# A change to a kernel

A Trainium2 kernel in Tile for eight cores. Each change is traced through the code before it is run; then its result is given, and at the end why.

## The inputs

From the reference program:

~~~python
kernel_name = 'mk_seq_postln_d1_jaxref_r8_d99791'
_drawn_inputs = setup_float32
def setup_float32(seed: int=0):
    np.random.seed(seed)
    _w = jnp.asarray
    def _L0_attn_setup():
        import jax, jax.numpy as jnp
        import numpy as np
        D_MODEL = 128
        N_HEADS = 16
        HEAD_DIM = D_MODEL // N_HEADS
        SCALE = HEAD_DIM ** (-0.5)
        MIN_VAL = jnp.finfo(jnp.float32).min
        def _split_heads(y):
            B, T, _ = y.shape
            return y.reshape(B, T, N_HEADS, HEAD_DIM).transpose(0, 2, 1, 3)
        key = jax.random.key(0)
        ks = jax.random.split(key, 7)
        B, T = (1, 256)
        s = D_MODEL ** (-0.5)
        return {'x': jax.random.normal(ks[0], (B, T, D_MODEL), dtype=jnp.float32), 'Wq': jax.random.normal(ks[1], (D_MODEL, D_MODEL), dtype=jnp.float32) * s, 'Wk1': jax.random.normal(ks[2], (D_MODEL, D_MODEL), dtype=jnp.float32) * s, 'Wk2': jax.random.normal(ks[3], (D_MODEL, D_MODEL), dtype=jnp.float32) * s, 'Wv': jax.random.normal(ks[4], (D_MODEL, D_MODEL), dtype=jnp.float32) * s, 'Wo': jax.random.normal(ks[5], (D_MODEL, D_MODEL), dtype=jnp.float32) * s, 'lambda_logit': jnp.zeros((N_HEADS,), dtype=jnp.float32)}
    _L0_attn_in = _L0_attn_setup()
    def _L0_ffn_setup():
        import jax, jax.numpy as jnp
        import numpy as np
        E = 8
        K = 2
        D = 128
        H = 4 * D
        EPS = 1e-05
        TEMP = 1.5
        key = jax.random.key(0)
        ks = jax.random.split(key, 6)
        B, T = (2, 256)
        x = jax.random.normal(ks[0], (B, T, D), dtype=jnp.float32)
        gamma = jnp.ones((D,), dtype=jnp.float32)
        beta = jnp.zeros((D,), dtype=jnp.float32)
        router_w = jax.random.normal(ks[1], (E, D), dtype=jnp.float32) * 0.02
        W1 = jax.random.normal(ks[2], (E, D, H), dtype=jnp.float32) * 0.02
        W2 = jax.random.normal(ks[3], (E, H, D), dtype=jnp.float32) * 0.02
        return {'x': x, 'gamma': gamma, 'beta': beta, 'router_w': router_w, 'W1': W1, 'W2': W2}
    _L0_ffn_in = _L0_ffn_setup()
    _d = {'L0_attn_x': _L0_attn_in['x'], 'L0_attn_Wq': _L0_attn_in['Wq'], 'L0_attn_Wk1': _L0_attn_in['Wk1'], 'L0_attn_Wk2': _L0_attn_in['Wk2'], 'L0_attn_Wv': _L0_attn_in['Wv'], 'L0_attn_Wo': _L0_attn_in['Wo'], 'L0_attn_lambda_logit': _L0_attn_in['lambda_logit'], 'L0_ffn_gamma': _L0_ffn_in['gamma'], 'L0_ffn_beta': _L0_ffn_in['beta'], 'L0_ffn_router_w': _L0_ffn_in['router_w'], 'L0_ffn_W1': _L0_ffn_in['W1'], 'L0_ffn_W2': _L0_ffn_in['W2']}
    _x0 = _d['L0_attn_x']
    _d['L0_attn_x'] = jax.random.normal(jax.random.fold_in(jax.random.key(0), 1), (8, 512, 128), dtype=_x0.dtype)
    del _x0
    return _d
def setup_float32(seed=0):
    import zlib
    import numpy as np
    out = dict(_drawn_inputs(seed))
    spreads = {'L0_attn_lambda_logit': (0.0, 0.8), 'L0_ffn_gamma': (1.0, 0.6), 'L0_ffn_beta': (0.0, 0.8)}
    factors = {'L0_ffn_router_w': 8.0, 'L0_ffn_W1': 8.0, 'L0_ffn_W2': 8.0}
    for name, (base, spread) in spreads.items():
        noise = np.random.default_rng([zlib.crc32(name.encode()), seed]).standard_normal(out[name].shape)
        drawn = base * np.exp(spread * noise) if base else spread * noise
        out[name] = jnp.asarray(drawn.astype(out[name].dtype))
    for name, factor in factors.items():
        out[name] = (out[name] * factor).astype(out[name].dtype)
    return out
def setup_inputs():
    return {k: jnp.asarray(v).astype(jnp.bfloat16) for k, v in setup_float32(0).items()}
~~~

## The kernel

This version passes the check below. Parts that the changes do not touch are left out, as marked.

~~~python
import concourse.bass as bass
import concourse.tile as tile
from concourse import mybir
from concourse.libnrt import PhysicalAddress, logical_to_physical_core_id
from concourse.kernels.custom_comms.operand import get_peer_info
F32 = mybir.dt.float32
BF = mybir.dt.bfloat16
FH = mybir.dt.float16
ALU = mybir.AluOpType
ACT = mybir.ActivationFunctionType
ET = mybir.EngineType
AX = mybir.AxisListType
SCALE = 8 ** -0.5
EPS = 1e-5
VC = 9
class Plan:
    SYNC = 0.1
    def __init__(self, pools):
        self.pools, self.tasks, self.order, self.tail = dict(pools), {}, [], {}
    def add(self, name, eng, dur, deps, fn, alloc=None, free=(), lat=0.0, prio=None):
        assert name not in self.tasks, name
        self.tasks[name] = dict(
            eng=eng, dur=dur, deps=[d for d in deps if d in self.tasks], fn=fn, alloc=alloc, free=free,
            lat=lat, prio=prio)
        missing = [d for d in deps if d not in self.tasks]
        assert not missing, (name, missing)
    def solve(self):
        tasks = self.tasks
        names = list(tasks)
        after = {n: [] for n in names}
        for n in names:
            for d in tasks[n]["deps"]:
                after[d].append(n)
        rank = {}
        for n in reversed(names):
            t = tasks[n]
            rank[n] = t["dur"] + t["lat"] + max(
                [rank[m] + self.SYNC for m in after[n]] + [self.tail.get(n, 0.0)])
        for n in names:
            if tasks[n]["prio"] is not None:
                rank[n] = tasks[n]["prio"]
        free_at = {p: [0.0] * k for p, k in self.pools.items()}
        idle = {}
        done, start = {}, {}
        waiting = set(names)
        index = {n: k for k, n in enumerate(names)}
        while waiting:
            best = None
            for n in waiting:
                t = tasks[n]
                if any(d not in done for d in t["deps"]):
                    continue
                at = idle.get(t["eng"], 0.0)
                for d in t["deps"]:
                    same = tasks[d]["eng"] == t["eng"]
                    at = max(at, done[d] + (0.03 if same else self.SYNC))
# ... lines 57 to 76 left out
        return max(done.values())
    def emit(self):
        self.solve()
        for n in self.order:
            self.tasks[n]["fn"]()
def input_shard_spec():
    return {"L0_attn_x": (("core_a", "core_b", "hbm"), None, None)}
def kernel(tc, ins, outs):
# ... lines 85 to 87 left out
    with (
# ... lines 89 to 91 left out
        tc.tile_pool(name="dram", bufs=1, space=bass.MemoryType.DRAM) as dp,
        tc.psum_pool(name="psS", bufs=2) as psS,
        tc.psum_pool(name="psU", bufs=4) as psU,
    ):
        xs = cp.tile([128, 4, 128], BF, name="xs")
        wraw = cp.tile([128, 5, 128], BF, name="wraw")
        lamr = cp.tile([128, 16], BF, name="lamr")
        gb = cp.tile([128, 2], BF, name="gb")
        rwr = cp.tile([8, 128], BF, name="rwr")
        w1 = cp.tile([128, 8, 512], BF, name="w1")
        w2 = cp.tile([128, 8, 4, 128], BF, name="w2")
        warm = cp.tile([128, 1], F32, name="warm")
        ident = cp.tile([128, 128], BF, name="ident")
        qm = cp.tile([128, 16], F32, name="qm")
        ones = cp.tile([128, 128], BF, name="ones")
        va = cp.tile([128, 4, 16, VC], FH, name="va")
        identh = cp.tile([128, 128], FH, name="identh")
        identf = cp.tile([128, 128], F32, name="identf")
        phalf = cp.tile([128, 2], F32, name="phalf")
        mhalf = cp.tile([128, 2], F32, name="mhalf")
        xT = cp.tile([128, 512], BF, name="xT")
        wT = cp.tile([128, 5, 128], BF, name="wT")
        k1T = cp.tile([128, 512], FH, name="k1T")
        k2T = cp.tile([128, 512], FH, name="k2T")
        qT = cp.tile([128, 16, 512], FH, name="qT")
        qf = cp.tile([128, 512], FH, name="qf")
        lam = cp.tile([128, 16], F32, name="lam")
        rwT = cp.tile([128, 8], F32, name="rwT")
        gbf = cp.tile([128, 2], F32, name="gbf")
        def load_w(n, k, eng):
            eng.dma_start(out=wraw[:, n, :], in_=ins["L0_attn_" + k][:, :])
# ... lines 123 to 156 left out
        wu = psU.tile([128, 128], F32, name="wu", tag="U")
        for _ in range(16):
            nc.tensor.matmul(wu[:], ones[:], ones[:], start=True, stop=True)
        pt = psU.tile([128, 4, 128], BF, name="pt", tag="U")
# ... lines 161 to 163 left out
        def transpose_w(lo, hi):
            pw = psU.tile([128, hi - lo, 128], BF, name="pw", tag="U")
            for n in range(lo, hi):
                nc.tensor.transpose(pw[:, n - lo, :], wraw[:, n, :], ident[:])
            return pw
        pw = transpose_w(0, 3)
        nc.scalar.copy(wT[:, 0:3, :], pw[:])
        pk1 = psS.tile([128, 512], F32, name="pk1", tag="S")
        pq = psS.tile([128, 512], F32, name="pq", tag="S")
        nc.tensor.matmul(pk1[:], wT[:, 1, :], xT[:], start=True, stop=True)
        nc.tensor.matmul(pq[:], wT[:, 0, :], xT[:], start=True, stop=True)
        pk2 = psU.tile([128, 512], F32, name="pk2", tag="U")
# ... lines 176 to 181 left out
        kT = (k1T, k2T)
        E, CB, US, CF, O16, NUM, TT, FL, DS = {}, {}, {}, {}, {}, {}, {}, {}, {}
        for hf in range(2):
            US[hf] = cp.tile([128, 16, 2, 2, VC], F32, name=f"us{hf}")
            CF[hf] = cp.tile([128, 2, 16], BF, name=f"cf{hf}")
            DS[hf] = cp.tile([128, 16, 2], F32, name=f"ds{hf}")
            O16[hf] = cp.tile([128, 2, 16, 8], FH, name=f"o16{hf}")
            NUM[hf] = cp.tile([128, 16, 2, 8], F32, name=f"num{hf}")
            TT[hf] = cp.tile([128, 16, 2], F32, name=f"tt{hf}")
            FL[hf] = cp.tile([128, 16, 2], F32, name=f"fl{hf}")
        def z_of(hf, h0, h1, m):
            return US[hf][:, h0:h1, :, m, 8]
        def c_of(hf, h0, h1):
            return CF[hf][:, :, h0:h1].rearrange("p b h -> p h b")
        def nf_of(hf):
            return 1 if hf == 0 else 3
        def col(hf, j, qb):
            nf = nf_of(hf)
            return j * 256 + qb * 128 if j < nf else nf * 256
        def add_group(P, hf, h0, n, prev, direct, pool_a, pool_b):
# ... lines 202 to 209 left out
            def scores(i, m):
                if m not in g:
                    g[m] = ep.tile(
                        [128, n, wid], BF, name=f"e{m}{n}_{hf}",
                        bufs=sum(1 for z in groups if z[0] == hf and z[2] == n))
                s = psS.tile([128, 1024], F32, name="s", tag="S")
# ... lines 216 to 224 left out
            def exps(i, m):
                w = w0 + 128
                sv = g["s", i, m][:].rearrange("p (a c) -> p a c", a=step)
                nc.scalar.activation(g[m][:, i : i + step, 0:w], sv[:, :, 0:w], ACT.Exp, scale=SCALE)
            def select(i, m):
                a0 = (nf - 1) * 256
                dv = g[m][:, i : i + step, a0 : a0 + 512].rearrange(
                    "p h (t c) -> p h t c", c=256)[:, :, :, 0:128]
                nc.gpsimd.affine_select(
                    out=dv, in_=dv, pattern=[[0, step], [0, 2], [1, 128]], compare_op=ALU.is_ge,
                    fill=0.0, base=0, channel_multiplier=-1)
            def umm(i0, m):
                if "u" not in g:
                    g["u"] = psU.tile([128, n, 2, 2, VC], F32, name="u", tag="U")
                for qb in range(2):
                    last = 2 * hf + qb
                    for i in range(i0, i0 + step):
                        for j in range(last + 1):
                            c0 = col(hf, j, qb)
                            nc.tensor.matmul(
                                g["u"][:, i, qb, m, :], g[m][:, i, c0 : c0 + 128], va[:, j, h0 + i, :],
                                start=(j == 0), stop=(j == last))
            def ucopy():
                nc.vector.tensor_copy(
                    US[hf][:, h0:h1].rearrange("p h b m d -> p (h b m d)"),
                    g["u"][:].rearrange("p h b m d -> p (h b m d)"))
            def zlam():
                g["zl"] = wp.tile([128, n, 2], F32, name=f"zl{n}", bufs=8)
                nc.vector.tensor_tensor(
                    g["zl"][:], z_of(hf, h0, h1, 0), lam[:, h0:h1].unsqueeze(2).to_broadcast([128, n, 2]),
                    op=ALU.mult)
            def rz():
                g["rz"] = wp.tile([128, n, 2], F32, name=f"rz{n}", bufs=8)
                nc.vector.reciprocal(g["rz"][:], z_of(hf, h0, h1, 1))
            def cfac():
                nc.vector.tensor_tensor(c_of(hf, h0, h1), g["rz"][:], g["zl"][:], op=ALU.mult)
            def bcast_pe():
                dt = BF if direct == "dma" else F32
                cb = psU.tile([128, n, 256], dt, name="cbp", tag="U")
                g["cb"] = cb
                for i in range(n):
                    for qb in range(2):
                        c1 = CF[hf][:, qb, h0 + i : h0 + i + 1].to_broadcast([128, 128])
                        o = cb[:, i, qb * 128 : qb * 128 + 128]
                        if direct == "dma":
                            nc.tensor.transpose(o, c1, ident[:])
                        else:
                            nc.tensor.matmul(o, c1, ident[:], start=True, stop=True)
            def bcast_copy():
                cb = ep.tile(
                    [128, n, 256], BF, name=f"cb{n}",
                    bufs=sum(1 for z in groups if z[2] == n and z[3] != "psum"))
                if direct == "dma":
                    nc.sync.dma_start(out=cb[:], in_=g["cb"][:])
                else:
                    nc.vector.tensor_copy(cb[:], g["cb"][:])
                g["cb"] = cb
            def ctrans():
                g["ct"] = psU.tile([n, 2, 128], BF, name="ct", tag="U")
                for qb in range(2):
                    nc.tensor.transpose(g["ct"][:, qb, :], CF[hf][:, qb, h0:h1], ident[:])
            def ctcopy():
                g["cts"] = wp.tile([n, 2, 128], BF, name=f"cts{n}", bufs=8)
                nc.vector.tensor_copy(g["cts"][:], g["ct"][:])
            def cdma1():
                g["cd"] = dp.tile([n, 256], BF, name=f"cd{hf}_{h0}")
                nc.sync.dma_start(out=g["cd"][:], in_=g["cts"][:].rearrange("i b q -> i (b q)"))
            def cdma2():
                g["cb"] = ep.tile([128, n, 256], BF, name=f"cb{n}", bufs=sum(1 for z in groups if z[2] == n and z[3] != "psum"))
                nc.sync.dma_start(
                    out=g["cb"][:].rearrange("p i q -> p (i q)"),
                    in_=g["cd"][:].rearrange("i q -> (i q)").partition_broadcast(128))
            def mul_a():
                eng = nc.gpsimd if pool_a else nc.vector
                e2 = g[1][:, :, 0:w0].rearrange("p h (j c) -> p h j c", c=256)
                eng.tensor_tensor(
                    e2, e2, g["cb"][:].unsqueeze(2).to_broadcast([128, n, nf, 256]), op=ALU.mult)
            def mul_b():
                e2 = g[1][:, :, w0 : w0 + 128]
                eng = nc.gpsimd if pool_b else nc.vector
                eng.tensor_tensor(e2, e2, g["cb"][:, :, 128:256], op=ALU.mult)
            def emax():
                e1 = g[0][:, :, 0 : w0 + 128]
                nc.vector.tensor_tensor(e1, e1, g[1][:, :, 0 : w0 + 128], op=ALU.max)
            def dmm():
                g["d"] = psU.tile([128, n, 2], F32, name="d", tag="U")
                for qb in range(2):
                    last = 2 * hf + qb
                    for i in range(n):
                        for j in range(last + 1):
                            c0 = col(hf, j, qb)
                            nc.tensor.matmul(
                                g["d"][:, i, qb : qb + 1], g[0][:, i, c0 : c0 + 128], ones[:, 0:1],
                                start=(j == 0), stop=(j == last))
            def dcopy():
                nc.vector.tensor_copy(DS[hf][:, h0:h1], g["d"][:])
            nm = lambda k, *z: "/".join(map(str, (k, hf, h0) + z))
            F = lambda f, *z: (lambda: f(*z))
# ... lines 323 to 325 left out
            for i in range(0, n, step):
                for m in range(2):
# ... lines 328 to 339 left out
                    before = nm("u", i, m)
            P.add(nm("ucp"), "DVE", 0.07 + 0.07 * k, [before], F(ucopy), free=["U"], lat=0.1)
            P.add(nm("rz"), "DVE", 0.1, [nm("ucp")], F(rz), lat=0.1)
            P.add(nm("zl"), "DVE", 0.08, [nm("ucp"), "lam"], F(zlam), lat=0.1)
            P.add(nm("cf"), "DVE", 0.08, [nm("rz"), nm("zl")], F(cfac), lat=0.1)
            if direct:
                P.add(nm("bc"), "PE", 0.28 * k + 0.02, [nm("cf")], F(bcast_pe), alloc="U")
                if direct == "dma":
                    P.add(nm("cb"), "SP", 0.4, [nm("bc")], F(bcast_copy), free=["U"], lat=1.8)
                elif direct == "copy":
                    P.add(nm("cb"), "DVE", 0.07 + 0.53 * k, [nm("bc")], F(bcast_copy), free=["U"])
                else:
                    P.add(nm("cb"), "DVE", 0.0, [nm("bc")], lambda: None)
            else:
                P.add(nm("ct"), "PE", 0.2, [nm("cf")], F(ctrans), alloc="U")
                P.add(nm("cts"), "DVE", 0.2, [nm("ct")], F(ctcopy), free=["U"])
                P.add(nm("cd"), "SP", 0.4, [nm("cts")], F(cdma1), lat=1.8)
                P.add(nm("cb"), "SP", 0.4, [nm("cd")], F(cdma2), lat=2.4)
            slow = 2.0 if direct == "psum" else 1.0
            if pool_a:
                P.add(nm("ma"), "Pool", 0.1 + nf * 0.85 * k, [nm("cb")], F(mul_a))
            else:
                P.add(nm("ma"), "DVE", 0.07 + nf * 0.267 * k * slow, [nm("cb")], F(mul_a))
            if pool_b:
                P.add(nm("mb"), "Pool", 0.1 + 0.42 * k, [nm("cb")], F(mul_b))
            else:
                P.add(nm("mb"), "DVE", 0.07 + 0.133 * k * slow, [nm("cb"), nm("ma")], F(mul_b),
                      free=["U"] if direct == "psum" else [])
            P.add(nm("mx"), "DVE", 0.07 + (nf + 0.5) * 0.267 * k, [nm("ma"), nm("mb")], F(emax))
            P.add(nm("d"), "PE", ucost * n / step, [nm("mx")], F(dmm), alloc="U")
            P.add(nm("dc"), "DVE", 0.08, [nm("d")], F(dcopy), free=["U"], lat=0.1)
            GROUPS.setdefault(hf, []).append((h0, h1, nm("cf"), nm("dc")))
            return prev
        GROUPS = {}
        WARM = {0: 8, 1: 8}
        GATE_ACT = (0, 1, 2, 3, 4, 5, 6, 7)
        LAST_SC = []
        groups = [(1, 2 * h, 2, "copy" if h in (0, 1, 6, 7) else None, 0, 0) for h in range(8)]
        groups += [(0, 4 * h, 4, None, 0, 0) for h in range(3)] + [(0, 2 * h, 2, "psum", 0, 0) for h in (6, 7)]
        X2, XB, XF, WG = {}, {}, {}, {}
        G = {}
        def add_mid(P, hf):
            nm = lambda k, *z: "/".join(map(str, (k, hf) + z))
            def parts(h0, h1, step):
                us, cf = US[hf][:, h0:h1], c_of(hf, h0, h1)
                num, t, fl = NUM[hf][:, h0:h1], TT[hf][:, h0:h1], FL[hf][:, h0:h1]
                if step == 0:
                    nc.gpsimd.tensor_tensor(t, cf, z_of(hf, h0, h1, 1), op=ALU.mult)
                    nc.gpsimd.tensor_tensor(t, t, z_of(hf, h0, h1, 0), op=ALU.add)
                    nc.gpsimd.tensor_scalar(fl, z_of(hf, h0, h1, 0), 1e-6, None, op0=ALU.mult)
                else:
                    for b in range(2):
                        nc.gpsimd.tensor_tensor(
                            num[:, :, b], us[:, :, b, 1, 0:8],
                            cf[:, :, b].unsqueeze(2).to_broadcast([128, h1 - h0, 8]), op=ALU.mult)
                        nc.gpsimd.tensor_tensor(num[:, :, b], us[:, :, b, 0, 0:8], num[:, :, b], op=ALU.subtract)
            def heads(h0, h1, step):
                n = h1 - h0
                if step == 0:
                    G[hf, h0] = wp.tile([128, n, 2], F32, name=f"den{n}")
                den = G[hf, h0]
                flat = lambda a: a.rearrange("p h b -> p (h b)")
                if step == 0:
                    nc.vector.scalar_tensor_tensor(
                        flat(den[:]), flat(DS[hf][:, h0:h1]), 2.0, flat(TT[hf][:, h0:h1]),
                        op0=ALU.mult, op1=ALU.subtract)
                elif step == 1:
                    nc.vector.tensor_tensor(den[:], den[:], FL[hf][:, h0:h1], op=ALU.max)
                elif step == 2:
                    nc.vector.reciprocal(den[:], den[:])
                else:
                    nc.vector.tensor_tensor(
                        O16[hf][:, :, h0:h1, :].rearrange("p b h d -> p h b d"), NUM[hf][:, h0:h1],
                        den[:].unsqueeze(3).to_broadcast([128, n, 2, 8]), op=ALU.mult)
            def warm_pe(hf, z):
                if z == 0:
                    G["wm", hf] = psU.tile([128, 512], F32, name="wm", tag="U")
                nc.tensor.matmul(G["wm", hf][:], ident[:], xT[:], start=True, stop=True)
            def otrans():
                po = psU.tile([128, 2, 128], FH, name="po", tag="U")
                G["po", hf] = po
                for qb in range(2):
                    nc.tensor.transpose(
                        po[:, qb, :], O16[hf][:, qb].rearrange("p h d -> p (h d)"), identh[:])
            def ocopy():
                G["oT", hf] = wp.tile([128, 256], FH, name="oT")
                nc.scalar.copy(G["oT", hf][:], G["po", hf][:].rearrange("p b q -> p (b q)"))
            def ymm():
                y = psU.tile([128, 2, 128], F32, name="y", tag="U")
                G["y", hf] = y
                oTt = G["oT", hf][:].rearrange("p (q t) -> p t q", t=2)
                xTt = xT[:, hf * 256 : hf * 256 + 256].rearrange("p (q t) -> p t q", t=2)
                for t in range(2):
                    nc.tensor.matmul(y[:, t, :], oTt[:, t, :], wT[:, 4, :], start=True, stop=False)
                    nc.tensor.matmul(y[:, t, :], xTt[:, t, :], ident[:], start=False, stop=True)
            def stats():
                st = wp.tile([128, 2, 6], F32, name="st")
                mv = wp.tile([128, 2, 2], F32, name="mv")
                G["mv", hf] = mv
                for t in range(2):
                    nc.vector.bn_stats(st[:, t, :], G["y", hf][:, t, :])
                for t in range(2):
                    nc.vector.bn_aggr(mv[:, t, :], st[:, t, :])
            def scale():
                G["vs", hf] = wp.tile([128, 2], F32, name="vs")
                G["s", hf] = wp.tile([128, 2], F32, name="s")
                nc.gpsimd.tensor_scalar(
                    G["vs", hf][:], G["mv", hf][:, :, 1], 1.0 + EPS, EPS * EPS, op0=ALU.mult, op1=ALU.add)
                nc.gpsimd.tensor_tensor(G["s", hf][:], G["vs", hf][:], mhalf[:], op=ALU.pow)
            def norm():
                xh = wp.tile([128, 2, 128], F32, name="xh")
                G["xh", hf] = xh
                mv, s = G["mv", hf], G["s", hf]
                for t in range(2):
                    nc.vector.tensor_scalar(
                        xh[:, t, :], G["y", hf][:, t, :], mv[:, t, 0:1], s[:, t : t + 1],
                        op0=ALU.subtract, op1=ALU.mult)
            def residual():
                g = wp.tile([128, 2], F32, name="g")
                x2 = wp.tile([128, 2, 128], F32, name="x2")
                vs, mv = G["vs", hf], G["mv", hf]
                nc.gpsimd.tensor_scalar(g[:], mv[:, :, 1], 0.25, 0.25 * EPS, op0=ALU.mult, op1=ALU.add)
                nc.gpsimd.tensor_tensor(g[:], g[:], mhalf[:], op=ALU.pow)
                nc.gpsimd.tensor_tensor(vs[:], vs[:], phalf[:], op=ALU.pow)
                nc.gpsimd.tensor_tensor(g[:], g[:], vs[:], op=ALU.mult)
                for t in range(2):
                    nc.gpsimd.tensor_scalar(
                        x2[:, t, :], G["xh", hf][:, t, :], g[:, t : t + 1], None, op0=ALU.mult)
                X2[hf] = x2
            def xtrans():
                px = psU.tile([128, 2, 128], F32, name="px", tag="U")
                G["px", hf] = px
                for t in range(2):
                    nc.tensor.transpose(px[:, t, :], G["xh", hf][:, t, :], identf[:])
            def xb():
                XB[hf] = wp.tile([128, 2, 128], BF, name="xnb")
                nc.scalar.activation(
                    XB[hf][:], G["px", hf][:], ACT.Identity, scale=gbf[:, 0:1], bias=gbf[:, 1:2])
            def xf():
                XF[hf] = wp.tile([128, 2, 128], F32, name="xnf")
                nc.vector.tensor_scalar(
                    XF[hf][:], G["px", hf][:], gbf[:, 0:1], gbf[:, 1:2], op0=ALU.mult, op1=ALU.add)
            def logits():
                pl = psU.tile([128, 2, 8], F32, name="pl", tag="U")
                G["pl", hf] = pl
                for t in range(2):
                    nc.tensor.matmul(pl[:, t, :], XF[hf][:, t, :], rwT[:], start=True, stop=True)
            def top(step):
                if step == 0:
                    for n in ("lg", "m8", "rep", "zz", "th", "nu", "wg"):
                        G[n, hf] = wp.tile([128, 2, 8], F32, name=n)
                    G["sm", hf] = wp.tile([128, 2], F32, name="sm")
                lg, m8, rep, zz, th, nu, wg = (G[n, hf] for n in ("lg", "m8", "rep", "zz", "th", "nu", "wg"))
                sm = G["sm", hf]
                if step == 0:
                    nc.vector.tensor_copy(lg[:], G["pl", hf][:])
                    for t in range(2):
                        nc.vector.max(out=m8[:, t, :], in_=lg[:, t, :])
                    nc.vector.tensor_tensor(
                        zz[:], lg[:], m8[:, :, 0:1].to_broadcast([128, 2, 8]), op=ALU.subtract)
                elif step == 1:
                    nc.scalar.activation(th[:], zz[:], ACT.Tanh, scale=1.0 / 3.0)
                elif step == 2:
                    nc.vector.memset(m8[:, :, 2:8], 3.0e38)
                    for t in range(2):
                        nc.vector.match_replace(rep[:, t, :], m8[:, t, :], lg[:, t, :], -3.0e38)
                    nc.vector.tensor_tensor(rep[:], rep[:], lg[:], op=ALU.not_equal)
                else:
                    flat = lambda a: a.rearrange("p b e -> p (b e)")
                    nc.vector.tensor_scalar(zz[:], th[:], -1.0, 1.0, op0=ALU.mult, op1=ALU.add)
                    nc.vector.reciprocal(zz[:], zz[:])
                    nc.vector.scalar_tensor_tensor(
                        flat(nu[:]), flat(th[:]), 1.0, flat(zz[:]), op0=ALU.add, op1=ALU.mult)
                    nc.vector.reduce_sum(sm[:], nu[:], axis=AX.X)
                    nc.vector.tensor_tensor(wg[:], nu[:], rep[:], op=ALU.mult)
                    nc.vector.reciprocal(sm[:], sm[:])
                    nc.vector.tensor_tensor(
                        wg[:], wg[:], sm[:].unsqueeze(2).to_broadcast([128, 2, 8]), op=ALU.mult)
                    WG[hf] = wg
            for a0 in range(0, 16, 4):
                inside = [x[2] for x in GROUPS[hf] if a0 < x[1] and x[0] < a0 + 4]
                P.add(nm("p0", a0), "Pool", 0.6, inside, (lambda a=a0: parts(a, a + 4, 0)))
                P.add(nm("p1", a0), "Pool", 0.9, inside, (lambda a=a0: parts(a, a + 4, 1)))
            for a0, a1 in ((0, 12), (12, 16)):
                k = (a1 - a0) / 4
                dep = [nm(p, z) for p in ("p0", "p1") for z in range(a0, a1, 4)]
                dep += [x[3] for x in GROUPS[hf] if a0 < x[1] and x[0] < a1]
                for step, (dur, lat) in enumerate(
                        ((0.1, 0.1), (0.1, 0.1), (0.15, 0.1), (0.07 + 0.067 * k, 0.05))):
                    P.add(nm("den", a0, step), "DVE", dur, dep, (lambda a=a0, b=a1, s=step: heads(a, b, s)), lat=lat)
                    dep = [nm("den", a0, step)]
            P.add(nm("po"), "PE", 0.25, [nm("den", 0, 3), nm("den", 12, 3)], otrans, alloc="U")
            P.add(nm("oT"), "ACT", 0.3, [nm("po"), "wo"], ocopy, free=["U"])
            P.add(nm("y"), "PE", 0.35, [nm("oT")], ymm, alloc="U")
            P.add(nm("st"), "DVE", 0.6, [nm("y")], stats, lat=0.1)
            P.add(nm("s"), "Pool", 0.9, [nm("st")], scale)
            for z in range(WARM[hf]):
                P.add(nm("wm", z), "PE", 0.3, [nm("wm", z - 1) if z else nm("po")], lambda z=z: warm_pe(hf, z),
                      alloc=None if z else "U", free=["U"] if z == WARM[hf] - 1 else [], prio=-1.0)
            P.add(nm("xh"), "DVE", 0.5, [nm("s")], norm, free=["U"])
            P.add(nm("px"), "PE", 0.5, [nm("xh")], xtrans, alloc="U")
            P.add(nm("xb"), "ACT", 0.3, [nm("px"), "gbf"], xb)
            P.add(nm("xf"), "DVE", 0.45, [nm("px"), "gbf"], xf, free=["U"])
            P.add(nm("x2"), "Pool", 2.8, [nm("xh")], residual)
            def tail(P, prev):
                P.add(nm("pl"), "PE", 0.5, [nm("xf"), nm("hp", 1)], logits, alloc="U")
                P.add(nm("t0"), "DVE", 0.7, [nm("pl")], lambda: top(0), free=["U"], lat=0.05)
                P.add(nm("t2"), "DVE", 0.35, [nm("t0")], lambda: top(2))
                P.add(nm("th"), "ACT", 0.12, [nm("t0"), "silu"], lambda: top(1))
                P.add(nm("t3"), "DVE", 1.2, [nm("th"), nm("t2")], lambda: top(3))
            return tail
        mine = [cp.tile([128, 2, 128], BF, name=f"mine{hf}") for hf in range(2)]
        def add_ffn(P, hf, prev, tail, P3):
            nm = lambda k, *z: "/".join(map(str, (k, hf) + z))
            def up(e):
                hp = psS.tile([128, 4, 256], F32, name="hp", tag="S")
                G["hp", hf, e] = hp
                for f in range(4):
                    nc.tensor.matmul(
                        hp[:, f, :], w1[:, e, f * 128 : f * 128 + 128],
                        XB[hf][:].rearrange("p b t -> p (b t)"), start=True, stop=True)
            def act(e):
                G["hT", hf, e] = wp.tile([128, 4, 256], BF, name="hT", bufs=4)
                nc.scalar.activation(G["hT", hf, e][:], G["hp", hf, e][:], ACT.Silu)
            def down(e):
                yp = psU.tile([128, 2, 128], F32, name="yp", tag="U")
                G["yp", hf, e] = yp
                for t in range(2):
                    for f in range(4):
                        nc.tensor.matmul(
                            yp[:, t, :], G["hT", hf, e][:, f, t * 128 : t * 128 + 128], w2[:, e, f, :],
                            start=(f == 0), stop=(f == 3))
            def gate(e):
                acc = X2[hf]
                for t in range(2):
                    nc.vector.scalar_tensor_tensor(
                        acc[:, t, :], G["yp", hf, e][:, t, :], WG[hf][:, t, e : e + 1], acc[:, t, :],
                        op0=ALU.mult, op1=ALU.add)
            def gate_act(e):
                G["gy", hf, e] = wp.tile([128, 2, 128], F32, name="gy", bufs=4)
                for t in range(2):
                    nc.scalar.activation(
                        G["gy", hf, e][:, t, :], G["yp", hf, e][:, t, :], ACT.Copy,
                        scale=WG[hf][:, t, e : e + 1])
            def gate_add(e):
                nc.gpsimd.tensor_tensor(X2[hf][:], X2[hf][:], G["gy", hf, e][:], op=ALU.add)
            def last(step):
                acc = X2[hf]
                if step == 0:
                    st = wp.tile([128, 2, 6], F32, name="st3")
                    mv = wp.tile([128, 2, 2], F32, name="mv3")
# ... lines 591 to 595 left out
                elif step == 1:
                    rs = wp.tile([128, 2], F32, name="rs3")
                    G["rs3", hf] = rs
                    nc.gpsimd.tensor_scalar(rs[:], G["mv3", hf][:, :, 1], EPS, None, op0=ALU.add)
                    nc.gpsimd.tensor_tensor(rs[:], rs[:], mhalf[:], op=ALU.pow)
                else:
                    mv, rs = G["mv3", hf], G["rs3", hf]
                    for t in range(2):
                        nc.vector.tensor_scalar(
                            mine[hf][:, t, :], acc[:, t, :], mv[:, t, 0:1], rs[:, t : t + 1],
                            op0=ALU.subtract, op1=ALU.mult)
            for e in range(8):
                P.add(nm("hp", e), "PE", 0.45, [nm("xb"), "w"] + LAST_SC, lambda e=e: up(e), alloc="S")
                LAST_SC[:] = [nm("hp", e)]
                if e == 1:
                    tail(P, prev)
                P.add(nm("si", e), "ACT", 0.91, [nm("hp", e)] + prev, lambda e=e: act(e), free=["S"], alloc="H")
                prev = [nm("si", e)]
            for e in range(8):
                P.add(nm("yp", e), "PE", 0.46, [nm("si", e)] + ([nm("yp", e - 1)] if e else []), lambda e=e: down(e),
                      alloc="U", free=["H"])
                more = [nm("ac", e - 1)] if e else [nm("x2")]
                if hf == 1 and e in GATE_ACT:
                    P.add(nm("ga", e), "ACT", 0.5, [nm("yp", e), nm("t3")], lambda e=e: gate_act(e), free=["U"], alloc="Y")
                    P.add(nm("ac", e), "Pool", 0.7, [nm("ga", e)] + more, lambda e=e: gate_add(e), free=["Y"])
                else:
                    P.add(nm("ac", e), "DVE", 0.54, [nm("yp", e), nm("t3")] + more, lambda e=e: gate(e),
                          free=["U"], lat=0.05)
            P3.add(nm("l0"), "DVE", 0.6, [nm("ac", 7)] if P is P3 else [], lambda: last(0), lat=0.1)
            P3.add(nm("l1"), "Pool", 0.9, [nm("l0")], lambda: last(1))
            P3.add(nm("l2"), "DVE", 0.5, [nm("l1")], lambda: last(2))
            return prev
        def pools():
            return {"S": 2, "U": 4, "H": 4, "Y": 4}
        def setup_tasks(P):
            def w3():
                G["pw2"] = transpose_w(3, 4)
            def w3_copy():
                nc.vector.tensor_copy(wT[:, 3:4, :], G["pw2"][:])
            def qscale(h):
                nc.vector.tensor_scalar(
                    qT[:, h, 256:512], qf[:, 256:512], qm[:, h : h + 1], None, op0=ALU.mult)
            def qplace(h):
                c = slice(0, 512 if h >= 4 else 256)
                nc.sync.dma_start(out=qT[8 * h : 8 * h + 8, h, c], in_=qf[8 * h : 8 * h + 8, c])
            def values_mm():
                pv = psU.tile([128, 4, 128], F32, name="pv", tag="U")
                G["pv"] = pv
                for b in range(4):
                    nc.tensor.matmul(
                        pv[:, b, :], xT[:, b * 128 : b * 128 + 128], wT[:, 3, :], start=True, stop=True)
            def values_copy():
                nc.vector.tensor_copy(
                    va[:, :, :, 0:8].rearrange("p b h d -> p (b h) d"),
                    G["pv"][:].rearrange("p b (h d) -> p (b h) d", d=8))
            def lam_exp():
                nc.scalar.activation(lam[:], lamr[:], ACT.Exp, scale=-1.0)
            def lam_rest():
                nc.vector.tensor_scalar_add(lam[:], lam[:], 1.0)
                nc.vector.reciprocal(lam[:], lam[:])
            def late_mm():
                pw3 = psU.tile([128, 2, 128], BF, name="pw3", tag="U")
                G["pw3"] = pw3
                nc.tensor.transpose(pw3[:, 0, :], wraw[:, 4, :], ident[:])
                nc.tensor.transpose(pw3[:, 1, 0:8], rwr[:], ident[0:8, 0:8])
            def late_copy():
                nc.vector.tensor_copy(wT[:, 4, :], G["pw3"][:, 0, :])
                nc.vector.tensor_copy(rwT[:], G["pw3"][:, 1, 0:8])
                nc.vector.tensor_copy(gbf[:], gb[:])
            def load_ffn():
                for h in range(2):
                    nc.sync.dma_start(
                        out=w1[:, 4 * h : 4 * h + 4, :],
                        in_=ins["L0_ffn_W1"][4 * h : 4 * h + 4].rearrange("e d f -> d e f"))
                    for e in range(4 * h, 4 * h + 4):
                        nc.sync.dma_start(
                            out=w2[:, e], in_=ins["L0_ffn_W2"][e].rearrange("(c p) d -> p c d", p=128))
            P.add("w2", "PE", 0.12, [], w3, alloc="U", prio=55.0)
            P.add("w2c", "DVE", 0.2, ["w2"], w3_copy, free=["U"], prio=3000.0)
            P.add("k2", "none", 0.0, [], lambda: None)
            P.add("va0", "PE", 0.5, ["w2c"], values_mm, alloc="U", prio=900.0)
            for h in range(2, 4):
                P.add(f"q1{h}", "DVE", 0.2, [], lambda h=h: qscale(h), prio=2500.0)
            for h in [4, 5, 6, 7, 8, 9, 10, 11, 12, 13, 14, 15, 0, 1, 2, 3]:
                P.add(f"q0{h}", "SP", 0.4, [], lambda h=h: qplace(h), lat=2.0, prio=1000.0)
                if h >= 4:
                    P.add(f"q1{h}", "none", 0.0, [f"q0{h}"], lambda: None)
            P.add("w", "SP", 4.0, ["q03"], load_ffn, lat=6.0, prio=900.0)
            P.add("va", "DVE", 0.6, ["va0"], values_copy, free=["U"], prio=1700.0)
            P.add("le", "ACT", 0.1, [], lam_exp, prio=50.0)
            P.add("lam", "DVE", 0.4, ["le"], lam_rest, prio=1500.0)
            P.add("wo0", "PE", 0.2, ["va"], late_mm, alloc="U", prio=40.0)
            P.add("wo", "DVE", 0.35, ["wo0"], late_copy, free=["U"], prio=40.0)
            P.add("gbf", "DVE", 0.0, ["wo"], lambda: None)
        def build(P, P3):
            setup_tasks(P)
            prev = []
            for hf, h0, n, *how in groups:
                prev = add_group(P, hf, h0, n, prev, *how)
            tails = {}
            for hf in (1, 0):
                tails[hf] = add_mid(P, hf)
            P.add("silu", "ACT", 1.28, prev, lambda: None)
            prev = add_ffn(P, 1, ["silu"], tails[1], P)
            add_ffn(P, 0, prev, tails[0], P3)
        P1, P3 = Plan(pools()), Plan(pools())
        build(P1, P3)
        P1.emit()
        every = [cp.tile([128, 8, 256], BF, name=f"every{hf}") for hf in range(2)]
        def gather(hf, cc):
            for arm in tc.SwitchCoreId([ET.Pool, ET.SP], n=256):
                rank = arm.logical % 8
                def place(r):
                    return PhysicalAddress.from_phys(
                        logical_to_physical_core_id(arm.logical - rank + r, arm.node_id_4),
                        node_id=arm.node_id_4)
                root = place(0)
                if rank:
                    peer = get_peer_info(arm.pa, root)
                    cc.remote_dma(
                        every[hf][:, rank, :], mine[hf][:].rearrange("p t d -> p (t d)"),
                        remote_sem=cc.sems[hf], pid=root.pnc, routing_id=root.rid,
                        dma_engine_mask=peer.peer_dma_mask)
                else:
                    cc.wait_entry_barrier(synchronizes=[every[hf][:]])
                    dst = out[:, hf * 256 : hf * 256 + 256, :].rearrange("r (p t) d -> p r (t d)", t=2)
                    nc.sync.dma_start(out=dst[:, 0, :], in_=mine[hf][:].rearrange("p t d -> p (t d)"))
                    total = sum(
                        bin(get_peer_info(place(k), root).peer_dma_mask).count("1") for k in range(1, 8))
                    cc.wait_inc(cc.sems[hf], total, acquire=[every[hf][:]])
                    nc.sync.dma_start(out=dst[:, 1:8, :], in_=every[hf][:, 1:8, :])
        with tc.collective(
            replica_groups=[list(range(8))], shared_outs=[every[0][:], every[1][:]], sems=2
        ) as cc:
            gather(1, cc)
            P3.emit()
            gather(0, cc)
        guard.__exit__(None, None, None)
~~~

## The check

Each version is built for the chip and then run in the instruction-level simulator with its race detector on. The run must end, and the outputs must be finite and agree with the reference within bounds. A version can fail by a data race, a semaphore race, a deadlock, NaN or inf, wrong values, a read of memory that it has not written, or a refusal by the build. The simulator fills memory that was never written with NaN and refuses most reads of bytes that still belong to an earlier tile. Tile gives a tile its slot at its first write; tiles of one tag take their slots in the order in which the code first writes them, while other ready work may be reordered; a deadlock over slots is found when the kernel is built.

## Change 1, to the kernel above

~~~diff
--- before.py
+++ after.py
@@ -12,6 +12,7 @@
 AX = mybir.AxisListType
 SCALE = 8 ** -0.5
 EPS = 1e-5
+Z_LOW, Z_HIGH = 1e-15, 1e15
 VC = 9
 class Plan:
     SYNC = 0.1
@@ -377,8 +378,10 @@
         groups = [(1, 2 * h, 2, "copy" if h in (0, 1, 6, 7) else None, 0, 0) for h in range(8)]
         groups += [(0, 4 * h, 4, None, 0, 0) for h in range(3)] + [(0, 2 * h, 2, "psum", 0, 0) for h in (6, 7)]
         X2, XB, XF, WG = {}, {}, {}, {}
+        for hf in range(2):
+            X2[hf] = cp.tile([128, 2, 128], F32, name=f"x2{hf}")
         G = {}
-        def add_mid(P, hf):
+        def add_mid(P, hf, slow=False):
             nm = lambda k, *z: "/".join(map(str, (k, hf) + z))
             def parts(h0, h1, step):
                 us, cf = US[hf][:, h0:h1], c_of(hf, h0, h1)
@@ -456,7 +459,7 @@
                         op0=ALU.subtract, op1=ALU.mult)
             def residual():
                 g = wp.tile([128, 2], F32, name="g")
-                x2 = wp.tile([128, 2, 128], F32, name="x2")
+                x2 = X2[hf]
                 vs, mv = G["vs", hf], G["mv", hf]
                 nc.gpsimd.tensor_scalar(g[:], mv[:, :, 1], 0.25, 0.25 * EPS, op0=ALU.mult, op1=ALU.add)
                 nc.gpsimd.tensor_tensor(g[:], g[:], mhalf[:], op=ALU.pow)
@@ -465,7 +468,6 @@
                 for t in range(2):
                     nc.gpsimd.tensor_scalar(
                         x2[:, t, :], G["xh", hf][:, t, :], g[:, t : t + 1], None, op0=ALU.mult)
-                X2[hf] = x2
             def xtrans():
                 px = psU.tile([128, 2, 128], F32, name="px", tag="U")
                 G["px", hf] = px
@@ -516,11 +518,11 @@
                     nc.vector.tensor_tensor(
                         wg[:], wg[:], sm[:].unsqueeze(2).to_broadcast([128, 2, 8]), op=ALU.mult)
                     WG[hf] = wg
-            for a0 in range(0, 16, 4):
+            for a0 in range(0, 0 if slow else 16, 4):
                 inside = [x[2] for x in GROUPS[hf] if a0 < x[1] and x[0] < a0 + 4]
                 P.add(nm("p0", a0), "Pool", 0.6, inside, (lambda a=a0: parts(a, a + 4, 0)))
                 P.add(nm("p1", a0), "Pool", 0.9, inside, (lambda a=a0: parts(a, a + 4, 1)))
-            for a0, a1 in ((0, 12), (12, 16)):
+            for a0, a1 in () if slow else ((0, 12), (12, 16)):
                 k = (a1 - a0) / 4
                 dep = [nm(p, z) for p in ("p0", "p1") for z in range(a0, a1, 4)]
                 dep += [x[3] for x in GROUPS[hf] if a0 < x[1] and x[0] < a1]
@@ -528,8 +530,8 @@
                         ((0.1, 0.1), (0.1, 0.1), (0.15, 0.1), (0.07 + 0.067 * k, 0.05))):
                     P.add(nm("den", a0, step), "DVE", dur, dep, (lambda a=a0, b=a1, s=step: heads(a, b, s)), lat=lat)
                     dep = [nm("den", a0, step)]
-            P.add(nm("po"), "PE", 0.25, [nm("den", 0, 3), nm("den", 12, 3)], otrans, alloc="U")
-            P.add(nm("oT"), "ACT", 0.3, [nm("po"), "wo"], ocopy, free=["U"])
+            P.add(nm("po"), "PE", 0.25, [] if slow else [nm("den", 0, 3), nm("den", 12, 3)], otrans, alloc="U")
+            P.add(nm("oT"), "ACT", 0.3, [nm("po")] + ([] if slow else ["wo"]), ocopy, free=["U"])
             P.add(nm("y"), "PE", 0.35, [nm("oT")], ymm, alloc="U")
             P.add(nm("st"), "DVE", 0.6, [nm("y")], stats, lat=0.1)
             P.add(nm("s"), "Pool", 0.9, [nm("st")], scale)
@@ -538,8 +540,8 @@
                       alloc=None if z else "U", free=["U"] if z == WARM[hf] - 1 else [], prio=-1.0)
             P.add(nm("xh"), "DVE", 0.5, [nm("s")], norm, free=["U"])
             P.add(nm("px"), "PE", 0.5, [nm("xh")], xtrans, alloc="U")
-            P.add(nm("xb"), "ACT", 0.3, [nm("px"), "gbf"], xb)
-            P.add(nm("xf"), "DVE", 0.45, [nm("px"), "gbf"], xf, free=["U"])
+            P.add(nm("xb"), "ACT", 0.3, [nm("px")] + ([] if slow else ["gbf"]), xb)
+            P.add(nm("xf"), "DVE", 0.45, [nm("px")] + ([] if slow else ["gbf"]), xf, free=["U"])
             P.add(nm("x2"), "Pool", 2.8, [nm("xh")], residual)
             def tail(P, prev):
                 P.add(nm("pl"), "PE", 0.5, [nm("xf"), nm("hp", 1)], logits, alloc="U")
@@ -605,8 +607,9 @@
                             mine[hf][:, t, :], acc[:, t, :], mv[:, t, 0:1], rs[:, t : t + 1],
                             op0=ALU.subtract, op1=ALU.mult)
             for e in range(8):
-                P.add(nm("hp", e), "PE", 0.45, [nm("xb"), "w"] + LAST_SC, lambda e=e: up(e), alloc="S")
+                P.add(nm("hp", e), "PE", 0.45, [nm("xb")] + LAST_SC, lambda e=e: up(e), alloc="S")
                 LAST_SC[:] = [nm("hp", e)]
+                P.tasks[nm("hp", e)]["deps"] += ["w"] if "w" in P.tasks else []
                 if e == 1:
                     tail(P, prev)
                 P.add(nm("si", e), "ACT", 0.91, [nm("hp", e)] + prev, lambda e=e: act(e), free=["S"], alloc="H")
@@ -698,9 +701,97 @@
             P.add("silu", "ACT", 1.28, prev, lambda: None)
             prev = add_ffn(P, 1, ["silu"], tails[1], P)
             add_ffn(P, 0, prev, tails[0], P3)
+        flag = cp.tile([1, 1], mybir.dt.int32, name="flag")
+        good = cp.tile([128, 2, 64], BF, name="good")
+        RV = []
+        def add_flag(P):
+            def check(hf):
+                z = US[hf][:, :, :, :, 8].rearrange("p h b m -> p (h b m)")
+                cl = wp.tile([128, 64], F32, name="cl")
+                nc.gpsimd.tensor_scalar(cl[:], z, Z_LOW, Z_HIGH, op0=ALU.max, op1=ALU.min)
+                nc.gpsimd.tensor_tensor(good[:, hf, :], cl[:], z, op=ALU.is_equal)
+            def total():
+                pf = psU.tile([1, 128], F32, name="pf", tag="U")
+                G["pf"] = pf
+                nc.tensor.matmul(
+                    pf[:], ones[:, 0:1], good[:].rearrange("p h z -> p (h z)"), start=True, stop=True)
+            def to_int():
+                fs = wp.tile([1, 1], F32, name="fs")
+                nc.vector.reduce_sum(fs[:], G["pf"][:], axis=AX.X)
+                nc.vector.tensor_copy(flag[:], fs[:])
+            def load():
+                RV.append(nc.values_load(flag[0:1, 0:1], min_val=0, max_val=128 * 128))
+            for hf in range(2):
+                P.add(f"ck{hf}", "Pool", 0.8, [f"ucp/{hf}/{h0}" for z, h0, *_ in groups if z == hf],
+                      lambda hf=hf: check(hf), prio=0.0)
+            P.add("ckt", "PE", 0.15, ["ck0", "ck1"], total, alloc="U", prio=0.0)
+            P.add("cki", "DVE", 0.3, ["ckt"], to_int, free=["U"], prio=0.0)
+            P.add("ckl", "none", 0.0, ["cki", "hp/0/6"], load)
+        def slow_attention():
+            for hf in range(2):
+                for qb in range(2):
+                    nk = 2 * hf + qb + 1
+                    qc = slice((nk - 1) * 128, nk * 128)
+                    for h in range(16):
+                        s = psS.tile([128, 2, 512], F32, name="s", tag="S")
+                        for m in range(2):
+                            nc.tensor.matmul(
+                                s[:, m, 0 : nk * 128], qT[:, h, qc], kT[m][:, 0 : nk * 128],
+                                start=True, stop=True)
+                        et = ep.tile([128, 2, 1024], BF, name="e02_1", bufs=8)
+                        e = et[:].bitcast(F32)[:, :, 0 : nk * 128]
+                        nc.vector.tensor_copy(e, s[:, :, 0 : nk * 128])
+                        diag = e[:, :, (nk - 1) * 128 : nk * 128]
+                        nc.gpsimd.affine_select(
+                            out=diag, in_=diag, pattern=[[0, 2], [-1, 128]], compare_op=ALU.is_ge,
+                            fill=-3.0e38, base=0, channel_multiplier=1)
+                        sm = wp.tile([128, 4, 2], F32, name="slow_sm")
+                        mx, z, rz, dn = (sm[:, i, :] for i in range(4))
+                        nc.vector.reduce_max(mx, e, axis=AX.X)
+                        nc.vector.tensor_scalar(mx, mx, -SCALE, None, op0=ALU.mult)
+                        for m in range(2):
+                            nc.scalar.activation(
+                                e[:, m, :], e[:, m, :], ACT.Exp, scale=SCALE, bias=mx[:, m : m + 1],
+                                accum_out=z[:, m : m + 1])
+                        nc.vector.reciprocal(rz, z)
+                        nc.vector.tensor_tensor(rz[:, 1:2], rz[:, 1:2], lam[:, h : h + 1], op=ALU.mult)
+                        nc.vector.tensor_scalar(e[:, 0, :], e[:, 0, :], rz[:, 0:1], None, op0=ALU.mult)
+                        nc.vector.scalar_tensor_tensor(
+                            e[:, 0, :], e[:, 1, :], rz[:, 1:2], e[:, 0, :], op0=ALU.mult, op1=ALU.subtract)
+                        nc.vector.scalar_tensor_tensor(
+                            e[:, 1, :], e[:, 0, :], -1.0, e[:, 0, :], op0=ALU.mult, op1=ALU.max)
+                        nc.vector.reduce_sum(dn[:, 0:1], e[:, 1, :], axis=AX.X)
+                        nc.vector.tensor_scalar(dn[:, 0:1], dn[:, 0:1], 1e-6, None, op0=ALU.max)
+                        nc.vector.reciprocal(dn[:, 1:2], dn[:, 0:1])
+                        a = et[:, 1, 0 : nk * 128].bitcast(FH)
+                        nc.vector.tensor_scalar(
+                            a, e[:, 0, :], dn[:, 1:2], -1.0, op0=ALU.mult, op1=ALU.mult)
+                        pa = psU.tile([128, 512], FH, name="pa", tag="U")
+                        for j in range(nk):
+                            nc.tensor.transpose(
+                                pa[:, j * 128 : j * 128 + 128], a[:, j * 128 : j * 128 + 128], identh[:])
+                        at = et[:, 0, 0 : nk * 128].bitcast(FH)
+                        nc.vector.tensor_copy(at, pa[:, 0 : nk * 128])
+                        po = psU.tile([128, 8], F32, name="po8", tag="U")
+                        for j in range(nk):
+                            nc.tensor.matmul(
+                                po[:], at[:, j * 128 : j * 128 + 128], va[:, j, h, 0:8],
+                                start=(j == 0), stop=(j == nk - 1))
+                        nc.vector.tensor_copy(O16[hf][:, qb, h, :], po[:])
+        def slow_path():
+            slow_attention()
+            P, rest = Plan(pools()), Plan(pools())
+            LAST_SC[:] = []
+            tails = {hf: add_mid(P, hf, True) for hf in (1, 0)}
+            P.add("silu", "ACT", 1.28, [], lambda: None)
+            add_ffn(P, 0, add_ffn(P, 1, ["silu"], tails[1], P), tails[0], rest)
+            P.emit()
         P1, P3 = Plan(pools()), Plan(pools())
         build(P1, P3)
+        add_flag(P1)
         P1.emit()
+        with tc.If(RV[0] < 128 * 128):
+            slow_path()
         every = [cp.tile([128, 8, 256], BF, name=f"every{hf}") for hf in range(2)]
         def gather(hf, cc):
             for arm in tc.SwitchCoreId([ET.Pool, ET.SP], n=256):
~~~

### Trace

**Step 1, the hunks.**
- `Z_LOW, Z_HIGH` are constants 1e-15 and 1e15.
- `X2[hf]` becomes two `cp` tiles, x20 and x21, [128,2,128] F32. `residual` writes them in place of a `wp` tile.
- `add_mid(..., slow=False)`: with `slow` it drops the p0/p1/den tasks and the deps on den, `wo` and `gbf`.
- `add_ffn`: dep `"w"` is appended only if the plan has it.
- New tiles: `flag` int32 [1,1], `good` BF [128,2,64], `cl` and `fs` in `wp`, `pf` under tag U.
- `add_flag` adds ck0, ck1 (Pool), ckt (PE), cki (DVE), ckl (register load).
- `slow_attention` uses tags S, U and `e02_1`, tile `slow_sm`, and writes `O16`.
- `slow_path` emits a second plan inside `tc.If(RV[0] < 128 * 128)`.

**Step 2, plan edges in the normal path.** With `slow=False` the loops are `range(0, 16, 4)` and the same pair of ranges, so the old deps return. For `hp`, deps are built as `[nm("xb")] + LAST_SC`, and `add` makes a fresh list from them. The later `+= ["w"]` therefore changes only that task, not LAST_SC. P1 contains `"w"`, so both halves keep the wait in the plan. `solve` reads deps only at emit. The old edges are kept.

**Step 3, does P3 still find its data?** P3 holds l0, l1, l2 of half 0. `last` takes `acc = X2[hf]`, here X2[0]. Its writers are `residual` (x2/0), then `gate` for e = 0..7, all in P1 or again in the branch. If X2 were still a `wp` tile made in `residual`, the branch would rebind the Python name to a tile written only when the branch runs, and P3 would read unwritten bytes on the normal path. Both paths now name x20, so the line `x2 = X2[hf]` closes this. `mine[1]` is one `cp` tile for both paths too. `rest` is never emitted, and P3 comes after the branch in either case.

**Step 4, the check on Pool.** `US[hf][:, :, :, :, 8]` has steps h 36, b 18, m 9 with counts 16, 2, 2. It merges into step 9, count 64, which matches `cl` [128,64]. Are all 64 written before ck0? For half 0, groups start at 0, 4, 8, 12, 14 with n 4, 4, 4, 2, 2, covering 16 heads. For half 1, eight groups of 2 do. Names `ucp/0/12` and so on match `nm("ucp")`. Each `u` tile holds both qb, both m and VC = 9 columns, and `ucopy` moves all of it. Pool operands are all SBUF, so the rule against Pool in PSUM is met.

**Step 5, the count.** `total` multiplies `ones[:, 0:1]` [128,1] by `good` as [128,128], giving [1,128] F32, 512 bytes in one bank. Each column is at most 128, exact. `start=True` is on the only matmul of that tile. `reduce_sum` gives 128 x 128 = 16384, exact in F32, and the copy makes int32 16384. The load bound is `max_val=128 * 128`, inclusive of 16384 as named. Would a right input fail the test? z is a sum of exp(0.35 s) over keys. Projections of unit normals with weights scaled by 128^-0.5 give scores, over 8 lanes, of order a few units, so z lies far inside 1e-15..1e15. The comparison of an unclamped value with itself in F32 is exact. The branch is not taken.

**Step 6, slots of tag U.** ckt has `alloc="U"`, cki has `free=["U"]`, so the planner counts this tile. cki depends only on ckt, and ckt on Pool work that needs no U tile after the `ucp` tasks. No holder waits on it in a circle. `cl` is written and consumed in one function, likewise `fs`; any slot count of one or more works.

**Step 7, the register load.** ckl depends on cki and `hp/0/6`; its engine name "none" gives it a place in the order only. The actual wait is the data edge from the DVE write of `flag` to the load, which Tile makes. Does an engine that waits at the load hold back something the flag needs? The flag's chain Pool, PE, DVE is emitted before ckl, so each queue has its part ahead of its own load. `RV[0]` is filled before `tc.If` because `P1.emit()` runs first.

**Step 8, slow attention shapes.** The branch must still build. nk = 1, 2, 3, 4. First trip: hf 0, qb 0, qc 0:128, scores [128 q, 128 k] per m. Middle: hf 1, qb 0, nk 3, qc 256:384, 384 columns. Last: nk 4, 512 columns, 2048 bytes. `s` is [128,2,512] F32, so m = 0 fills one bank and m = 1 the next; no matmul crosses a bank. `et` is [128,2,1024] BF, 4096 bytes, and as F32 [128,2,512]. The group tiles of name `e02_1` use `bufs` = 8, the count of half-1 groups with n = 2, and `bufs=8` agrees. `wid` is left out, but `select` reaches column 1024 there, so the size is not below this one.

**Step 9, overlaps inside `et`.** `a` takes the first nk*256 bytes of row 1, where |e| lies. The `reduce_sum` of row 1 comes earlier, and `a` reads row 0 only. `at` overwrites row 0 after `a` has consumed it. Tile tracks these same-tile accesses. The Trainium skill's page on VectorE warns that the drain does not make a same-engine read after write safe; here Tile's semaphores cover the `mx`, `rz`, `dn` chain.

**Step 10, legality there.** `accum_out` is F32 SBUF. Matmul pairs are FH with FH: `qT` with `kT`, `at` with `va`. `pa` is FH from FH input with `identh`, at most 1024 bytes, even runs. `po8` takes 8 F32 columns. Pool's `affine_select` works on SBUF. No DVE instruction has two PSUM inputs. All SBUF pairs start at partition 0. Signs: row 0 becomes c·e1 − e0, and `-1.0` flips it, matching the fast numerator.

**Step 11, the slow plan.** Does `P.add` assert on a missing name? `po` has [], `oT` [po], `xb` [px], `pl` needs xf and `hp/hf/1`, added before `tail` at e = 1. `th` needs "silu", which is added before `add_ffn`. `LAST_SC[:] = []` removes old names, which would otherwise trip the assertion. `ac/0` needs x2, present. Planner pools start with S 2, U 4, H 4, Y 4, and `slow_attention` holds nothing afterwards. `wp`'s slot count is in left-out lines; most of its per-half tiles have consumers that follow directly, `xnb` and `wg` are read by all eight experts of their half, and no circle shows.

**Step 12, space.** `cp` gains 2048 + 256 + 32 bytes, `wp` loses its `x2` slots and gains `cl`, `fs` and `slow_sm`, a few hundred bytes per slot. Growth is small; the total cannot be formed from what is printed.

**Step 13, weighing.** No fault is found. The riskiest new access is P3's read of X2[0] past a branch not taken, closed by `X2[hf] = cp.tile(...)` with `x2 = X2[hf]`. The remaining risk is in how the builder handles the long branch, its slots and the collective after it. The forecast is a pass.

Verdict before the run: it passes the check (chance of passing: 77 in 100).

### Result

The version was refused by the build.

~~~text
AssertionError: tensor_tensor on nc.gpsimd: is_equal with in0 dt.float32, in1 dt.float32 and out dt.bfloat16 has no Pool-engine datapath: with a floating-point out the Pool engine runs only pow, or add, subtract and mult on floating-point inputs (neuron-cc: NCC_IBIR766 "the Pool engine only supports pow/add/subtract/mult for float TensorTensor", or NCC_IXCG966 / NCC_IXCG083 when in0 is a 32- or 64-bit integer); use nc.vector.tensor_tensor
~~~

## Trying a fix

The message says that `tensor_tensor` on `nc.gpsimd` with `is_equal`, both inputs float32 and a bfloat16 output, has no Pool datapath: with a floating-point output only pow, add, subtract and mult run there. The one printed line with those operands is in `check`, added by the change: `cl` and `z` are F32 and `good` is BF. Step 4 of the trace looked at the memory of the Pool operands, not at the operation. The `tensor_scalar` clamp before it is a different instruction, which the message does not name. The other printed Pool `tensor_tensor` calls use mult, add, subtract or pow. A repair must compare on an engine that has the operation while `good` stays BF for the matmul with `ones`. Subtracting on Pool would still leave a test against zero, so the comparison moves to `nc.vector`, which already runs `not_equal` in `top`.

~~~diff
--- before.py
+++ after.py
@@ -710,5 +710,5 @@
                 cl = wp.tile([128, 64], F32, name="cl")
                 nc.gpsimd.tensor_scalar(cl[:], z, Z_LOW, Z_HIGH, op0=ALU.max, op1=ALU.min)
-                nc.gpsimd.tensor_tensor(good[:, hf, :], cl[:], z, op=ALU.is_equal)
+                nc.vector.tensor_tensor(good[:, hf, :], cl[:], z, op=ALU.is_equal)
             def total():
                 pf = psU.tile([1, 128], F32, name="pf", tag="U")
~~~

The comparison runs on the engine that the message names, with the same operands and the same 0 or 1 in BF, so the count stays 16384. No tile or byte is added. The plan still books `ck0` and `ck1` as Pool tasks; Tile orders Pool's write of `cl` before the DVE read, and no circle forms. The larger risk is a second fault in the register load or the branch, which this refusal hid. A pass is moderately likely. Chance of passing: 63 in 100.

The patched version passed the check.

The pass confirms that the comparison was the refused operation and that no second fault lay behind it for this check; the patched version was not run on a chip. By step 5's estimate the branch is not taken on these inputs, so the pass says little about the values that the slow path computes. The patch cures the fault. It gives up Pool as the place of the comparison, while the plan still books `ck0` and `ck1` wholly there. "A repair must compare on an engine that has the operation" is too strong: the message restricts the `tensor_tensor` form.

## Why change 1 failed

The rule comes from the build's message and concerns the instruction form together with its operation and output type, not where the operands lie. Before the change the printed kernel kept to it: its two-tensor operations on `nc.gpsimd` stayed within the allowed four, and `ALU.max` and `ALU.not_equal` between two tensors were issued on `nc.vector`.

On a chip. The build refuses this version, so no program exists and nothing reaches a chip.

The trace in hindsight. Step 4 visited the line and closed it with "Pool operands are all SBUF", which settles only memory access. It never set the operation, the instruction form and the BF output against what Pool can run. Step 5 then took up the comparison's numerical exactness, taking for granted that the instruction exists. Step 10 checked legality only in the slow path, and step 13's "No fault is found" rests on that gap.

Step 12's first figures hold: two `X2` tiles are 2048 bytes and `good` is 256. The 32 for `flag` is its padded size, not its 4 bytes of data. Step 8's columns, banks and 4096 bytes recount correctly. Step 13 placed the remaining risk in the long branch and the collective, and the patched version passed with both unchanged.

To carry over. When a change adds a two-tensor op on `nc.gpsimd` with a floating-point output, check the op itself against the message's list (pow, or add, subtract and mult on floating-point inputs) as well as where its operands lie; a comparison or max between two float tensors is refused there.
